# A change to a kernel

A Trainium2 kernel in Tile for eight cores. Each change is traced through the code before it is run; then its result is given, and at the end why.

## The inputs

From the reference program:

~~~python
kernel_name = 'mk_sandwich_d1_jaxref_r8_2fe901'
~~~

The reference program's inputs, by name, type and shape, before any split over the cores:

~~~text
L0_attn_x: bfloat16 [1, 2048, 128]
L0_attn_Wq: bfloat16 [128, 128]
L0_attn_Wk: bfloat16 [128, 128]
L0_attn_Wv: bfloat16 [128, 128]
L0_attn_gq: bfloat16 [8]
L0_attn_gk: bfloat16 [8]
L0_attn_Wo: bfloat16 [128, 128]
L0_attn_bo: bfloat16 [128]
L0_attn_ln_w: bfloat16 [128]
L0_attn_ln_b: bfloat16 [128]
L0_ffn_ln_gamma: bfloat16 [128]
L0_ffn_ln_beta: bfloat16 [128]
L0_ffn_router_w: bfloat16 [128, 8]
L0_ffn_gate_up_w: bfloat16 [8, 128, 1024]
L0_ffn_down_w: bfloat16 [8, 512, 128]
L0_ffn_shared_gate_up_w: bfloat16 [128, 256]
L0_ffn_shared_down_w: bfloat16 [128, 128]
~~~

## The kernel

This version passes the check below.

~~~python
import math
import numpy as np
import concourse.bass as bass
import concourse.tile as tile
from concourse import mybir
F32 = mybir.dt.float32
BF16 = mybir.dt.bfloat16
F16 = mybir.dt.float16
ACT = mybir.ActivationFunctionType
ALU = mybir.AluOpType
AX = mybir.AxisListType
NCORES = 8
D = 128
H = 16
HD = 8
TOK = 256
NT = TOK // 128
THRESH = 0.29514
SHARP = 15.0
EPS = 1e-5
E = 8
F = 512
FC = F // 128
SIG10 = 1.0 / (1.0 + math.exp(-10.0))
SIGM10 = 1.0 / (1.0 + math.exp(10.0))
ALL = [list(range(NCORES))]
GROUPS = [(0, 0), (0, 64), (1, 0), (1, 64)]
M = 64
HPM = 128 // M
def input_shard_spec():
    return {"L0_attn_x": (None, ("core_a", "core_b", "hbm"), None)}
def kernel(tc, ins, outs):
    nc = tc.nc
    out = outs[0]
    pid = nc.vector.partition_id()
    NG = len(GROUPS)
    eye = np.eye(128, dtype=np.float16)
    hm = np.zeros((128, H, 32), np.float16)
    for p in range(128):
        hm[p, p // HD, :] = 1.0
    rep = np.zeros((128, 128), np.float16)
    for p in range(128):
        rep[p % HD, p] = 1.0
    iot = np.tile(np.arange(E, dtype=np.float16), (128, 1))
    cen = (np.eye(128) - 1.0 / 128.0).astype(np.float16)
    eye_d = nc.inline_tensor(eye, name="eye_table")
    c16_d = nc.inline_tensor(np.concatenate([rep, hm.reshape(128, -1), iot, cen], axis=1), name="c16_table")
    pos = np.zeros((128, HPM), np.float32)
    for p in range(128):
        pos[p, (p // HD) % HPM] = 1.0
    c32 = np.concatenate([pos, np.full((128, 1), math.sqrt(EPS * D)), np.eye(128)[:, :2], np.ones((128, M))], axis=1).astype(np.float32)
    c32_d = nc.inline_tensor(c32, name="c32_table")
    with (
        tc.sbuf_pool(name="const", bufs=1) as cst,
        tc.sbuf_pool(name="work", bufs=2) as wk,
        tc.sbuf_pool(name="sig", bufs=7) as sgp,
        tc.psum_pool(name="ps_s", bufs=3) as ps_s,
        tc.psum_pool(name="ps_m", bufs=1) as ps_m,
        tc.sbuf_pool(name="gath", bufs=1) as gp,
        tc.manual_schedule(engines={mybir.EngineType.PE, mybir.EngineType.Activation, mybir.EngineType.DVE, mybir.EngineType.Pool}),
    ):
        x_sb = cst.tile([128, NT, D], BF16, name="x_sb")
        nc.sync.dma_start(out=x_sb[:], in_=ins["L0_attn_x"][0].rearrange("(n p) d -> p n d", p=128))
        ident = cst.tile([128, 128], F16, name="ident")
        nc.scalar.dma_start(out=ident[:], in_=eye_d[:])
        wall = cst.tile([128, 3, D], BF16, name="wall")
        nc.sync.dma_start(out=wall[:, 1, :], in_=ins["L0_attn_Wk"][:, :])
        nc.scalar.dma_start(out=wall[:, 0, :], in_=ins["L0_attn_Wq"][:, :])
        lnwb = cst.tile([128, 2], BF16, name="lnwb")
        nc.sync.dma_start(out=lnwb[:, 0:1], in_=ins["L0_attn_ln_w"][:].rearrange("(p o) -> p o", o=1))
        nc.sync.dma_start(out=lnwb[:, 1:2], in_=ins["L0_attn_ln_b"][:].rearrange("(p o) -> p o", o=1))
        consts = cst.tile([128, 256 + H * 32 + E], F16, name="consts")
        nc.sync.dma_start(out=consts[:], in_=c16_d[:])
        nc.sync.dma_start(out=wall[:, 2, :], in_=ins["L0_attn_Wv"][:, :])
        rep_t = consts[0:HD, 0:128]
        hmask = consts[:, 128 : 128 + H * 32].rearrange("p (h q) -> p h q", h=H)
        iota = consts[:, 128 + H * 32 : 128 + H * 32 + E]
        cen_t = consts[:, 128 + H * 32 + E :]
        g8 = cst.tile([HD, 2], BF16, name="g8")
        nc.gpsimd.dma_start(out=g8[:, 0:1], in_=ins["L0_attn_gq"][:].rearrange("(p o) -> p o", o=1))
        nc.gpsimd.dma_start(out=g8[:, 1:2], in_=ins["L0_attn_gk"][:].rearrange("(p o) -> p o", o=1))
        mhalf = cst.tile([128, 1], F32, name="mhalf")
        nc.gpsimd.memset(mhalf[:], -0.5)
        ones = cst.tile([128, 512], F16, name="ones")
        nc.vector.memset(ones[:], 1.0)
        mine = gp.tile([128, 2 * TOK], F16, name="mine")
        every = gp.tile([128, NCORES, 2 * TOK], F16, name="every")
        fin = gp.tile([128, NT, D], BF16, name="fin")
        evs = [gp.tile([M, NCORES, D], BF16, name=f"ev{g}") for g, (n, p0) in enumerate(GROUPS)]
        ccm = tc.collective(replica_groups=ALL, shared_outs=[every[:]] + [e[:] for e in evs], sems=1 + NG)
        cc = ccm.__enter__()
        warm = wk.tile([128, 1], F32, name="warm")
        nc.scalar.activation(out=warm[:], in_=ones[:, 0:1], func=ACT.Sqrt)
        idle_ps = ps_m.tile([128, 512], F32, name="idle_ps", tag="acc")
        def keep_warm(k, ps=None):
            for _ in range(k):
                nc.tensor.matmul(idle_ps[:] if ps is None else ps, lhsT=ones[:, 0:128], rhs=ones[:], start=True, stop=True, skip_group_check=True)
        keep_warm(7)
        st = wk.tile([128, NT, 6], F32, name="st")
        mv = cst.tile([128, NT, 2], F32, name="mv")
        xch = wk.tile([128, NT, D], F16, name="xch")
        for n in range(NT):
            nc.vector.bn_stats(out=st[:, n, :], in_=x_sb[:, n, :])
        for n in range(NT):
            nc.vector.bn_aggr(out=mv[:, n, :], in_=st[:, n, :])
        va = wk.tile([128, 2, NT], F32, name="va")
        nc.vector.tensor_scalar(out=va[:, 1, :], in0=mv[:, :, 1], scalar1=1.0 + EPS, scalar2=EPS * EPS, op0=ALU.mult, op1=ALU.add)
        nc.vector.tensor_scalar(out=va[:, 0, :], in0=mv[:, :, 1], scalar1=EPS, scalar2=None, op0=ALU.add)
        sd = wk.tile([128, 2, NT], F32, name="sd")
        nc.scalar.activation(out=sd[:], in_=va[:], func=ACT.Sqrt)
        rs = cst.tile([128, 2, NT], F32, name="rs")
        nc.vector.reciprocal(out=rs[:], in_=sd[:])
        for n in range(NT):
            nc.vector.tensor_scalar(out=xch[:, n, :], in0=x_sb[:, n, :], scalar1=mv[:, n, 0:1], scalar2=rs[:, 1, n : n + 1], op0=ALU.subtract, op1=ALU.mult)
        rv = wk.tile([128, NT], F32, name="rv")
        nc.vector.tensor_tensor(out=rv[:], in0=rs[:, 0, :], in1=sd[:, 1, :], op=ALU.mult)
        xT_ps = ps_s.tile([128, NT, 128], F16, name="xT_ps", tag="s")
        xT = wk.tile([128, NT, 128], F16, name="xT")
        xTs = wk.tile([128, NT, 128], F16, name="xTs")
        for n in range(NT):
            nc.tensor.transpose(xT_ps[:, n, :], xch[:, n, :], ident[:])
        keep_warm(1)
        for n in range(NT):
            nc.vector.tensor_scalar(out=xTs[:, n, :], in0=xT_ps[:, n, :], scalar1=lnwb[:, 0:1], scalar2=lnwb[:, 1:2], op0=ALU.mult, op1=ALU.add)
        nc.scalar.copy(out=xT[:], in_=xT_ps[:])
        qk_ps = ps_s.tile([128, NT, 512], F32, name="qk_ps", tag="s")
        for n in range(NT):
            nc.tensor.matmul(qk_ps[:, n, 0 : 2 * D], lhsT=xTs[:, n, :], rhs=wall[:, 0:2, :], start=True, stop=True)
        vg_ps = ps_s.tile([128, 2, 512], F32, name="vg_ps", tag="s")
        for n in range(NT):
            nc.tensor.matmul(vg_ps[:, 0, n * D : (n + 1) * D], lhsT=xT[:, n, :], rhs=wall[:, 2, :], start=True, stop=True)
        nc.tensor.matmul(vg_ps[:, 0, NT * D : NT * D + 2], lhsT=rep_t, rhs=g8[:], start=True, stop=True)
        gcol = cst.tile([128, 2], F32, name="gcol")
        keep_warm(4)
        qT = cst.tile([128, TOK], F16, name="qT")
        sq = wk.tile([128, NT, 2 * H, HD], F32, name="sq")
        ss = wk.tile([128, NT, 2 * H], F32, name="ss")
        nrm = wk.tile([128, NT, 2 * H], F32, name="nrm")
        rn = wk.tile([128, NT, 2 * H], F32, name="rn")
        qkh = wk.tile([128, NT, 2 * H, HD], F16, name="qkh")
        dummy = wk.tile([128, 1], F32, name="dummy")
        qmg = [cst.tile([128, H, M], F16, name=f"qm{g}") for g, (n, p0) in enumerate(GROUPS)]
        def make_qm(g, h0, h1):
            n, p0 = GROUPS[g]
            m = M
            a = m // 32
            nc.vector.tensor_tensor(
                out=qmg[g][:, h0:h1, :].rearrange("p h (a q) -> p h a q", q=32),
                in0=qT[:, n * 128 + p0 : n * 128 + p0 + m].rearrange("p (o a q) -> p o a q", o=1, q=32).to_broadcast([128, h1 - h0, a, 32]),
                in1=hmask[:, h0:h1, :].unsqueeze(2).to_broadcast([128, h1 - h0, a, 32]),
                op=ALU.mult,
            )
        v_sb = wk.tile([128, NT, D], F32, name="v_sb")
        bd = cst.tile([128, 2, H, HD], F16, name="bd")
        def l2_scale(n):
            nc.vector.scalar_tensor_tensor(
                out=qkh[:, n],
                in0=rn[:, n, :].unsqueeze(2).to_broadcast([128, 2 * H, HD]),
                scalar=1e12,
                in1=qk_ps[:, n, 0 : 2 * D].rearrange("p (h d) -> p h d", d=HD),
                op0=ALU.min,
                op1=ALU.mult,
            )
        def l2_transpose(n):
            qkT_ps = (ps_s if n else ps_m).tile([128, 2, 128], F16, name="qkT_ps", tag="s" if n else "m")
            for t in (0, 1):
                nc.tensor.transpose(qkT_ps[:, t, :], qkh[:, n, t * H : (t + 1) * H, :].rearrange("p h d -> p (h d)"), ident[:])
            return qkT_ps
        def l2_copy(n, qkT_ps):
            nc.vector.tensor_copy(out=qT[:, n * 128 : (n + 1) * 128], in_=qkT_ps[:, 0, :])
            nc.vector.tensor_copy(out=mine[:, n * 128 : (n + 1) * 128], in_=qkT_ps[:, 1, :])
        for n in range(NT):
            nc.scalar.activation(out=sq[:, n].rearrange("p a b -> p (a b)"), in_=qk_ps[:, n, 0 : 2 * D], func=ACT.Square)
            nc.vector.tensor_reduce(out=ss[:, n, :], in_=sq[:, n], axis=AX.X, op=ALU.add)
        nc.scalar.copy(out=gcol[:], in_=vg_ps[:, 0, NT * D : NT * D + 2])
        for n in range(NT):
            nc.scalar.activation(out=nrm[:, n, :], in_=ss[:, n, :], func=ACT.Sqrt)
        nc.scalar.activation(out=dummy[:], in_=nrm[:, NT - 1, 0:1], func=ACT.Sigmoid)
        for n in range(NT):
            nc.vector.reciprocal(out=rn[:, n, :], in_=nrm[:, n, :])
            l2_scale(n)
        t_ps = [l2_transpose(n) for n in range(NT)]
        keep_warm(2)
        l2_copy(0, t_ps[0])
        make_qm(0, 0, 8)
        make_qm(0, 8, 16)
        l2_copy(1, t_ps[1])
        make_qm(1, 0, 8)
        make_qm(1, 8, 16)
        for n in range(NT):
            nc.scalar.activation(out=v_sb[:, n, :], in_=vg_ps[:, 0, n * D : (n + 1) * D], func=ACT.Copy, scale=rv[:, n : n + 1])
        for t in (1, 0):
            nc.gpsimd.tensor_scalar(out=bd[:, t], in0=hmask[:, :, 0:HD], scalar1=gcol[:, t : t + 1], scalar2=None, op0=ALU.mult)
        flags = {"started": False}
        accs = {}
        kv = [mine] + [None] * (NCORES - 1)
        def unit_list(g, js):
            m = M
            kts = [(j, n) for j in js for n in range(NT)]
            cols = [(j, n, c) for j, n in kts for c in range(0, H * m, 512)]
            return [(g, cols[i : i + 2]) for i in range(0, len(cols), 2)]
        def emit_s(u):
            g, cols = u
            ps = ps_s.tile([128, 2, 512], F32, name="s_ps", tag="s")
            q = qmg[g][:].rearrange("p h q -> p (h q)")
            for k, (j, n, c) in enumerate(cols):
                nc.tensor.matmul(ps[:, k, :], lhsT=kv[j][:, n * 128 : (n + 1) * 128], rhs=q[:, c : c + 512], start=True, stop=True)
            return ps
        def emit_sig(ps):
            sg = sgp.tile([128, 2, 512], F16, name="sg")
            nc.scalar.activation(out=sg[:], in_=ps[:], func=ACT.Sigmoid, bias=-SHARP * THRESH, scale=SHARP)
            return sg
        def emit_av(u, sg):
            g, cols = u
            m = M
            w = HD * (128 // m)
            acc = accs["acc"]
            for k, (j, n, c) in enumerate(cols):
                for b in range(4):
                    i = c // 128 + b
                    nc.tensor.matmul(
                        acc[:, g, i * w : (i + 1) * w],
                        lhsT=sg[:, k, b * 128 : (b + 1) * 128],
                        rhs=kv[j][:, TOK + n * 128 + i * w : TOK + n * 128 + (i + 1) * w],
                        start=not flags["started"],
                        stop=True,
                        skip_group_check=True,
                    )
                    flags["started"] = True
        EARLY = 4
        sched = []
        for g in range(EARLY):
            sched += [(u, False) for u in unit_list(g, [0])]
        NEARLY = len(sched)
        for g in range(NG):
            us = unit_list(g, range(0 if g >= EARLY else 1, NCORES))
            sched += [(u, i == len(us) - 1) for i, u in enumerate(us)]
        pend = []
        def push_s(i):
            u, last = sched[i]
            pend.append((u, emit_sig(emit_s(u)), last))
        push_s(0)
        push_s(1)
        for n in range(NT):
            nc.tensor.matmul(vg_ps[:, 1, n * D : (n + 1) * D], lhsT=mine[:, n * 128 : (n + 1) * 128], rhs=bd[:, 1].rearrange("p h d -> p (h d)"), start=True, stop=True)
        nc.vector.tensor_tensor(out=mine[:, TOK:], in0=vg_ps[:, 1, 0 : NT * D], in1=v_sb[:].rearrange("p n d -> p (n d)"), op=ALU.mult)
        inc = cc.remote_dma_broadcast_einops(every[:], mine[:], remote_sem=cc.sems[0], repeat="R p f -> S p R f")
        cc.wait_inc(cc.sems[0], inc, acquire=[every[:]])
        accs["acc"] = ps_m.tile([128, NG, D], F32, name="acc", tag="acc")
        make_qm(2, 0, H)
        make_qm(3, 0, H)
        for i in range(2, NEARLY):
            push_s(i)
            if len(pend) > 3:
                pu, psg, pl = pend.pop(0)
                emit_av(pu, psg)
        last_copy = None
        for j in range(1, NCORES):
            t = cst.tile([128, 2 * TOK], F16, name=f"kv{j}")
            last_copy = nc.vector.tensor_copy(out=t[:], in_=every[:, bass.ds((pid + j) % NCORES, 1), :].rearrange("p o f -> p (o f)"))
            kv[j] = t
        def later(d):
            tc.add_manual_dep(d.ins, last_copy.ins.name, mybir.DependencyInfo(mybir.DependencyClass.Sync, mybir.DependencyReason.DATA), reason="after the gather")
        def load(shape, src, name, dt=BF16):
            t = cst.tile(shape, dt, name=name)
            later(nc.sync.dma_start(out=t[:], in_=src))
            return t
        wo = load([128, D], ins["L0_attn_Wo"][:, :], "wo")
        c32_t = load([128, HPM + 3 + M], c32_d[:], "c32", F32)
        bob = load([128, D], ins["L0_attn_bo"][:].partition_broadcast(128), "bob")
        gbb = cst.tile([128, 2], BF16, name="gbb")
        later(nc.sync.dma_start(out=gbb[:, 0:1], in_=ins["L0_ffn_ln_gamma"][:].rearrange("(p o) -> p o", o=1)))
        later(nc.sync.dma_start(out=gbb[:, 1:2], in_=ins["L0_ffn_ln_beta"][:].rearrange("(p o) -> p o", o=1)))
        rw = load([128, E], ins["L0_ffn_router_w"][:, :], "rw")
        sgu = load([128, 256], ins["L0_ffn_shared_gate_up_w"][:, :], "sgu")
        sdn = load([128, D], ins["L0_ffn_shared_down_w"][:, :], "sdn")
        guw = cst.tile([128, E, 2 * F], BF16, name="guw")
        dnw = cst.tile([128, E, FC, D], BF16, name="dnw")
        for e in range(E):
            later(nc.sync.dma_start(out=guw[:, e, :], in_=ins["L0_ffn_gate_up_w"][e]))
            later(nc.sync.dma_start(out=dnw[:, e, :, :], in_=ins["L0_ffn_down_w"][e].rearrange("(c p) d -> p c d", p=128)))
        gMg = []
        xc = cst.tile([128, NT, D], F32, name="xc")
        var1 = cst.tile([128, NT], F32, name="var1")
        boc = cst.tile([128, D + 1], F32, name="boc")
        woc = cst.tile([128, D], F16, name="woc")
        bo16 = cst.tile([2, D + 1], F16, name="bo16")
        acc = accs["acc"]
        todo = []
        TO = {
            ("PE", "DVE"): 0.2, ("PE", "ACT"): 0.2, ("ACT", "PE"): 0.18, ("ACT", "DVE"): 0.15, ("DVE", "PE"): 0.16, ("DVE", "ACT"): 0.14,
            ("DVE", "DVE"): 0.12, ("POOL", "DVE"): 0.08, ("ACT", "POOL"): 0.05, ("ACT", "ACT"): 0.05,
        }
        class Tile:
            def __init__(self):
                self.readers = []
                self.t = None
        class Op:
            def __init__(self, eng, dur, prio, fn, deps=(), ring=None, bank=None, reads=(), acc=None, reserve=0, after=0.0, kind=None):
                self.eng, self.dur, self.prio, self.fn = eng, dur, prio, fn
                self.deps = list(deps)
                self.ring, self.bank, self.acc, self.reserve, self.after, self.kind = ring, bank, acc, reserve, after, kind
                self.start = self.end = None
                for t in reads:
                    t.readers.append(self)
                todo.append(self)
        class Done:
            def __init__(self, eng, end):
                self.eng, self.end, self.start = eng, end, end
        def T(*args, **kw):
            return wk.tile(*args, bufs=1, **kw)
        def f_xc():
            for n in range(NT):
                nc.vector.tensor_scalar(out=xc[:, n, :], in0=x_sb[:, n, :], scalar1=mv[:, n, 0:1], scalar2=None, op0=ALU.subtract)
            nc.vector.tensor_scalar(out=var1[:], in0=mv[:, :, 1], scalar1=1.0 + EPS, scalar2=1.0 + EPS + EPS * EPS, op0=ALU.mult, op1=ALU.add)
        def f_wo():
            wom = wk.tile([128, 2], F32, name="wom")
            nc.vector.tensor_reduce(out=wom[:, 0:1], in_=wo[:], axis=AX.X, op=ALU.add)
            nc.vector.tensor_reduce(out=wom[:, 1:2], in_=bob[:], axis=AX.X, op=ALU.add)
            nc.vector.tensor_scalar(out=wom[:], in0=wom[:], scalar1=1.0 / D, scalar2=None, op0=ALU.mult)
            nc.vector.tensor_scalar(out=woc[:], in0=wo[:], scalar1=wom[:, 0:1], scalar2=None, op0=ALU.subtract)
            nc.vector.tensor_scalar(out=boc[:, 0:D], in0=bob[:], scalar1=wom[:, 1:2], scalar2=None, op0=ALU.subtract)
            nc.vector.tensor_copy(out=boc[:, D:], in_=c32_t[:, HPM : HPM + 1])
        def f_bo():
            nc.vector.tensor_copy(out=bo16[:], in_=boc[0:2])
            bo32 = wk.tile([2, D + 1], F32, name="bo32")
            nc.vector.tensor_tensor(out=bo32[:], in0=boc[0:2], in1=bo16[:], op=ALU.subtract)
            nc.vector.tensor_scalar(out=bo32[:], in0=bo32[:], scalar1=c32_t[0:2, HPM + 2 : HPM + 3], scalar2=None, op0=ALU.mult)
            nc.vector.scalar_tensor_tensor(out=bo16[:], in0=bo16[:], scalar=c32_t[0:2, HPM + 1 : HPM + 2], in1=bo32[:], op0=ALU.mult, op1=ALU.add)
        o_xc = Op("DVE", 0.5, 5, f_xc)
        o_wo = Op("DVE", 1.3, 5, f_wo, after=4.5)
        o_bo = Op("DVE", 1.2, 5, f_bo, [o_wo])
        def gate_ops(g):
            n, p0 = GROUPS[g]
            b, v = Tile(), {}
            def mm():
                v["ps"] = ps_m.tile([128, M], F32, name="gt_ps", tag="m")
                nc.tensor.matmul(v["ps"][:], lhsT=bd[:, 0].rearrange("p h d -> p (h d)"), rhs=qT[:, n * 128 + p0 : n * 128 + p0 + M], start=True, stop=True)
            def mask():
                gM = cst.tile([128, HPM, M], F32, name=f"gM{g}")
                for hh in range(HPM):
                    nc.vector.tensor_scalar(out=gM[:, hh, :], in0=v["ps"][:], scalar1=c32_t[:, hh : hh + 1], scalar2=None, op0=ALU.mult)
                gMs[g] = gM
            gMs = gM_of
            o = Op("PE", 0.05, 4, mm, [o_bo], bank=b)
            return Op("DVE", 0.4, 5, mask, [o], reads=[b])
        gM_of = {}
        o_gM = [gate_ops(g) for g in range(NG)]
        o_s, o_sig, o_av, last_av = [], [], [], {}
        st = {}
        def unit_ops(i):
            u, last = sched[i]
            r = Tile()
            def fs():
                st["s", i] = emit_s(u)
            def fsig():
                st["g", i] = emit_sig(st.pop(("s", i)))
            o_s.append(Op("PE", 0.53, 3, fs, o_s[-1:], ring=r, kind="S"))
            deps = [o_s[-1]] + o_sig[-1:]
            if len(o_sig) + len(pend) >= 7:
                deps.append(o_av[len(o_sig) + len(pend) - 7])
            o_sig.append(Op("ACT", 0.904, 3, fsig, deps, reads=[r], kind="sig"))
            o_av.append(Op("PE", 0.2, 5, lambda: emit_av(u, st.pop(("g", i))), [o_sig[-1], o_av[-1]], acc="w", reserve=int(last), kind="av"))
            if last:
                last_av[u[0]] = o_av[-1]
        for k, (u, sg, last) in enumerate(pend):
            o_av.append(Op("PE", 0.2, 5, lambda u=u, sg=sg: emit_av(u, sg), [Done("ACT", 0.3 + 0.904 * k)] + o_av[-1:], acc="w", kind="av"))
        for i in range(NEARLY, len(sched)):
            unit_ops(i)
        be = 128 // M
        batches = [[E]] + [list(range(i, i + be)) for i in range(0, E, be)]
        NB = len(batches)
        ws = [len(es) * (FC if es[0] < E else 1) * M for es in batches]
        def rest(g):
            tail = g == NG - 1
            n, p0 = GROUPS[g]
            m = M
            P = slice(p0, p0 + m)
            pc = 1.0 - 0.1 * g
            pm = 3.0 + 0.3 * g
            v = {}
            def f_cg():
                v["cg"] = T([128, D], F16, name="cg", tag=f"cg{g}")
                nc.vector.tensor_copy(out=v["cg"][:], in_=acc[:, g, :])
                nc.vector.memset(acc[:, g, 0:m], 0.0)
            def f_cT():
                v["cT_ps"] = ps_m.tile([128, 128], F16, name="cT_ps", tag="m")
                nc.tensor.transpose(v["cT_ps"][:], v["cg"][:], ident[:])
            def f_gm():
                v["cT"] = T([128, HPM, m], F16, name="cT", tag=f"cT{g}")
                nc.vector.tensor_tensor(out=v["cT"][:], in0=v["cT_ps"][:].rearrange("p (a b) -> p a b", a=HPM), in1=gM_of[g][:], op=ALU.mult)
            def f_amm():
                v["s"] = T([128, 2], F32, name="s12", tag=f"s12{g}")
                v["junk"] = T([128, 2, D + 1], F32, name="junk", tag=f"junk{g}")
                a_ps = v["a"] = v["a_ps"] = ps_m.tile([128, D + 1], F32, name="a_ps", tag="m")
                if tail:
                    nc.tensor.matmul(a_ps[P, :], lhsT=ones[0:2, 0:m], rhs=bo16[:], start=True, stop=False)
                for hh in range(HPM):
                    nc.tensor.matmul(a_ps[P, 0:D], lhsT=v["cT"][:, hh, :], rhs=woc[:], start=hh == 0 and not tail, stop=hh == HPM - 1)
            def f_a():
                a = v["a"] = T([128, D + 1], F32, name="a", tag=f"a{g}")
                nc.gpsimd.memset(a[P, D:], math.sqrt(EPS * D))
                nc.vector.tensor_tensor(out=a[P, 0:D], in0=v["a_ps"][P, 0:D], in1=boc[P, 0:D], op=ALU.add)
            def f_s1():
                a, s = v["a"], v["s"]
                if tail:
                    nc.scalar.activation(out=v["junk"][P, 0], in_=a[P], func=ACT.Square, scale=1.0 / math.sqrt(D), accum_out=s[P, 0:1])
                else:
                    nc.vector.scalar_tensor_tensor(out=v["junk"][P, 0], in0=a[P], scalar=1.0 / D, in1=a[P], op0=ALU.mult, op1=ALU.mult, accum_out=s[P, 0:1])
            def f_s2():
                nc.vector.scalar_tensor_tensor(
                    out=v["junk"][P, 1, 0:D], in0=v["a"][P, 0:D], scalar=2.0 * (1.0 + EPS) / D, in1=xc[P, n, :], op0=ALU.mult, op1=ALU.mult, accum_out=v["s"][P, 1:2]
                )
            def f_r1():
                v["r1"] = T([128, 1], F32, name="r1", tag=f"r1{g}")
                nc.gpsimd.tensor_tensor(out=v["r1"][P], in0=v["s"][P, 0:1], in1=mhalf[P], op=ALU.pow)
            def f_v2():
                r1 = v["r1"]
                v2 = v["v2"] = T([128, 2], F32, name="v2", tag=f"v2{g}")
                nc.vector.scalar_tensor_tensor(out=v2[P, 0:1], in0=r1[P], scalar=-EPS * (1.0 + EPS), in1=v["s"][P, 1:2], op0=ALU.mult, op1=ALU.add)
                nc.vector.scalar_tensor_tensor(out=v2[P, 1:2], in0=v2[P, 0:1], scalar=r1[P], in1=var1[P, n : n + 1], op0=ALU.mult, op1=ALU.add)
            def f_r2():
                v["r2"] = T([128, 1], F32, name="r2", tag=f"r2{g}")
                nc.gpsimd.tensor_tensor(out=v["r2"][P], in0=v["v2"][P, 1:2], in1=mhalf[P], op=ALU.pow)
            def f_x1c():
                v["x1c"] = T([128, D], F32, name="x1c", tag=f"x1c{g}")
                nc.vector.scalar_tensor_tensor(out=v["x1c"][P], in0=v["a"][P, 0:D], scalar=v["r1"][P], in1=xc[P, n, :], op0=ALU.mult, op1=ALU.add)
            def f_xb():
                v["xb"] = T([128, D], F16, name="xb", tag=f"xb{g}")
                nc.vector.tensor_scalar(out=v["xb"][P], in0=v["x1c"][P], scalar1=v["r2"][P], scalar2=None, op0=ALU.mult)
            def f_bTmm():
                v["bT_ps"] = ps_m.tile([128, 128], F16, name="bT_ps", tag="m")
                nc.tensor.transpose(v["bT_ps"][:, :m], v["xb"][P], ident[P, p0 : p0 + m])
            def f_bT():
                v["bT"] = T([128, 128], F16, name="bT", tag=f"bT{g}")
                nc.vector.tensor_scalar(out=v["bT"][:, :m], in0=v["bT_ps"][:, :m], scalar1=gbb[:, 0:1], scalar2=gbb[:, 1:2], op0=ALU.mult, op1=ALU.add)
            def f_l():
                l_ps = ps_m.tile([128, 256], F32, name="l_ps", tag="m")
                v["l_ps"] = l_ps[:, 0:E]
                nc.tensor.matmul(v["l_ps"][P], lhsT=v["bT"][:, :m], rhs=rw[:], start=True, stop=True)
                gu = gus[0] = l_ps[:, 128:256].rearrange("p (a q) -> p a q", a=2)
                for i in range(2):
                    nc.tensor.matmul(gu[:, i, :], lhsT=sgu[:, i * 128 : (i + 1) * 128], rhs=v["bT"][:, :m], start=True, stop=True)
            def f_mx():
                v["mx"] = T([128, 8], F32, name="mx", tag=f"mx{g}")
                nc.vector.max(out=v["mx"][P], in_=v["l_ps"][P])
            def f_ix():
                ix = T([128, 8], mybir.dt.uint32, name="ix", tag=f"ix{g}")
                nc.vector.max_index(out=ix[P], in_max=v["mx"][P], in_values=v["l_ps"][P])
                e12 = v["e12"] = T([128, 3, E], F32, name="e12", tag=f"e12{g}")
                nc.vector.tensor_tensor(
                    out=e12[P, 0:2], in0=iota[P].unsqueeze(1).to_broadcast([m, 2, E]), in1=ix[P, 0:2].unsqueeze(2).to_broadcast([m, 2, E]), op=ALU.is_equal
                )
                nc.vector.tensor_tensor(out=e12[P, 2], in0=e12[P, 0], in1=e12[P, 1], op=ALU.subtract)
            def f_w2():
                mx = v["mx"]
                w2 = v["w2"] = T([128, 1], F32, name="w2", tag=f"w2{g}")
                nc.scalar.activation(out=w2[P], in_=mx[P, 1:2], func=ACT.Sigmoid, bias=mx[P, 0:1], scale=-1.0)
            def f_cm():
                v["comb"] = T([128, E], F16, name="comb", tag=f"comb{g}")
                e12 = v["e12"]
                nc.vector.scalar_tensor_tensor(out=v["comb"][P], in0=e12[P, 2], scalar=v["w2"][P], in1=e12[P, 1], op0=ALU.mult, op1=ALU.add)
            def f_cb():
                cb = v["cb"] = ps_m.tile([128, 512], F32, name="cb", tag="m")
                for e in range(E):
                    nc.tensor.matmul(
                        cb[:, e * m : (e + 1) * m], lhsT=v["comb"][P, e : e + 1].to_broadcast([m, 128]), rhs=ident[P, p0 : p0 + m], start=True, stop=True
                    )
            e0 = E // 2 if tail else 0
            def f_cbs():
                v["cbs"] = T([128, e0, m], F16, name="cbs")
                nc.scalar.copy(out=v["cbs"][:].rearrange("p e q -> p (e q)"), in_=v["cb"][:, : e0 * m])
            def f_combT():
                v["combT"] = T([128, E, m], F16, name="bTc", tag=f"bTc{g}")
                nc.vector.tensor_tensor(
                    out=v["combT"][:, e0:],
                    in0=v["cb"][:, e0 * m : E * m].rearrange("p (e q) -> p e q", q=m),
                    in1=v["bT"][:, :m].rearrange("p (o q) -> p o q", o=1).to_broadcast([128, E - e0, m]),
                    op=ALU.mult,
                )
            gus, gks, gcs, ps, sgs, hs = {}, {}, {}, {}, {}, {}
            bk = [Tile() for _ in range(6)]
            cg = Op("DVE", 0.28, 0, f_cg, [last_av[g]], acc="r", reserve=-1)
            cT = Op("PE", 0.07, 1, f_cT, [cg], bank=bk[0])
            gm = Op("DVE", 0.2, pc, f_gm, [cT, o_gM[g]], reads=[bk[0]])
            amm = Op("PE", 0.25 if tail else 0.13, 1, f_amm, [gm], bank=bk[1])
            a = amm if tail else Op("DVE", 0.2, pc, f_a, [amm], reads=[bk[1]])
            s1 = Op("ACT" if tail else "DVE", 0.25 if tail else 0.2, pc, f_s1, [a, amm], reads=[bk[1]] if tail else [])
            s2 = Op("DVE", 0.2, pc, f_s2, [a, amm] + ([s1] if tail else []), reads=[bk[1]] if tail else [])
            r1 = Op("POOL", 0.5, 0, f_r1, [s1])
            v2 = Op("DVE", 0.33, pc, f_v2, [r1, s2])
            x1c = Op("DVE", 0.27, pc + 0.05, f_x1c, [r1, v2], reads=[bk[1]] if tail else [])
            r2 = Op("POOL", 0.5, 0, f_r2, [v2])
            xb = Op("DVE", 0.2, pc, f_xb, [r2, x1c])
            bTm = Op("PE", 0.05, 1, f_bTmm, [xb], bank=bk[2])
            bT = Op("DVE", 0.22, pc, f_bT, [bTm], reads=[bk[2]])
            lm = Op("PE", 0.14, 1, f_l, [bT], bank=bk[3])
            mx = Op("DVE", 0.08, pc, f_mx, [lm], reads=[bk[3]])
            ix = Op("DVE", 0.45, pc, f_ix, [mx], reads=[bk[3]])
            w2 = Op("ACT", 0.19, 0, f_w2, [mx])
            cm = Op("DVE", 0.08, pc, f_cm, [ix, w2])
            cb = Op("PE", 0.27, 1, f_cb, [cm], bank=bk[4])
            combT = Op("DVE", 0.33 if tail else 0.6, pc, f_combT, [cb], reads=[bk[4]])
            if tail:
                cbs = Op("ACT", 0.27, 0, f_cbs, [cb], reads=[bk[4]])
            def gu_mm(k, half):
                if not half:
                    gus[k] = ps_s.tile([128, 2, 512], F32, name="gu_ps", tag="s")
                for i, e in enumerate(batches[k]):
                    for f in range(FC):
                        o = (i * FC + f) * m
                        w0 = half * F + f * 128
                        rhs = v["combT"][:, e, :m] if half and e >= e0 else v["bT"][:, :m]
                        nc.tensor.matmul(gus[k][:, half, o : o + m], lhsT=guw[:, e, w0 : w0 + 128], rhs=rhs, start=True, stop=True)
            def act_copy(k, half):
                gks[k, half] = T([128, ws[k]], BF16 if half else F16, name="gk", tag=f"gk{g}{k}{half}")
                nc.scalar.copy(out=gks[k, half][:, : ws[k]], in_=gus[k][:, half, : ws[k]])
            parts = [[k] for k in range(NB)] if tail else [list(range(0, 1 + NB // 2)), list(range(1 + NB // 2, NB))]
            part_of, off, wp = {}, {}, []
            for i, part in enumerate(parts):
                o = 0
                for k in part:
                    part_of[k], off[k] = i, o
                    o += ws[k]
                wp.append(o)
            def cut(ts, k):
                return ts[part_of[k]][:, off[k] : off[k] + ws[k]]
            def clip_part(k):
                i, w = part_of[k], ws[k]
                if i not in gcs:
                    gcs[i] = T([128, wp[i]], F16, name="gc", tag=f"gc{g}{i}")
                    ps[i] = T([128, wp[i]], BF16, name="p", tag=f"p{g}{i}")
                src = gks[k, 0][:, :w] if (k, 0) in gks else gus[k][:, 0, :w]
                nc.vector.tensor_scalar(out=cut(gcs, k), in0=src, scalar1=-10.0, scalar2=10.0, op0=ALU.max, op1=ALU.min)
            def sigma(i):
                sgs[i] = T([128, wp[i]], F16, name="sgm", tag=f"sgm{g}{i}")
                nc.scalar.activation(out=sgs[i][:], in_=gcs[i][:], func=ACT.Sigmoid)
            def p_part(k):
                w = ws[k]
                nc.vector.tensor_tensor(out=cut(ps, k), in0=cut(gcs, k), in1=gks[k, 1][:, :w] if (k, 1) in gks else gus[k][:, 1, :w], op=ALU.mult)
            def weigh(i):
                (k,) = parts[i]
                a = batches[k][0]
                sv = sgs[i][:].rearrange("p (e f q) -> p e f q", f=FC, q=m)
                nc.vector.tensor_tensor(out=sv, in0=sv, in1=v["cbs"][:, a : a + be].unsqueeze(2).to_broadcast([128, be, FC, m]), op=ALU.mult)
            def h_part(i):
                hs[i] = T([128, wp[i]], BF16, name="h", tag=f"h{g}{i}")
                nc.vector.tensor_tensor(out=hs[i][:], in0=ps[i][:], in1=sgs[i][:], op=ALU.mult)
            yT_ps = acc[:, g, 0:m]
            def y_mm(k):
                es = batches[k]
                nf = FC if es[0] < E else 1
                for i, e in enumerate(es):
                    for f in range(nf):
                        o = (i * nf + f) * m
                        nc.tensor.matmul(
                            yT_ps, lhsT=dnw[:, e, f, :] if e < E else sdn[:], rhs=cut(hs, k)[:, o : o + m], start=False, stop=True, skip_group_check=True
                        )
            ys, prev, gcd, pd, sgd = [], [], {}, {}, {}
            for k in range(NB):
                r = Tile() if k else bk[3]
                c0, c1 = (g, k, 0) in BY_ACT, (g, k, 1) in BY_ACT
                big = k > 0
                late = tail and big and batches[k][0] >= e0
                if not big:
                    gt = lm
                elif late:
                    gt = Op("PE", 0.27, 2, lambda k=k: gu_mm(k, 0), [bT] + prev, ring=r, kind="gu")
                else:
                    up_in = [] if tail else [combT]
                    gt = Op("PE", 0.53, 2, lambda k=k: (gu_mm(k, 0), gu_mm(k, 1)), [bT] + prev + up_in, ring=r, kind="gu")
                prev = [gt] if big else []
                src = gt
                if c0:
                    src = Op("ACT", 0.48, 2, lambda k=k: act_copy(k, 0), [gt], reads=[r])
                gcd[k] = Op("DVE", (0.2 if c0 else 0.6) if big else 0.14, pm if big else pc, lambda k=k: clip_part(k), [src] if big else [src, ix], reads=[] if c0 else [r])
                up = gt
                if late:
                    up = Op("PE", 0.27, 1.8, lambda k=k: gu_mm(k, 1), [combT, gt, src if c0 else gcd[k]])
                if c1:
                    up = Op("ACT", 0.48, 2, lambda k=k: act_copy(k, 1), [up], reads=[r])
                pd[k] = Op("DVE", (0.34 if c1 else 0.6) if big else 0.14, pm + 0.1 if big else pc, lambda k=k: p_part(k), [gcd[k], up], reads=[] if c1 else [r])
                if late:
                    r.readers.append(up)
                part = parts[part_of[k]]
                if all(kk in pd for kk in part):
                    i = part_of[k]
                    n1 = wp[i] / 512
                    sg = Op("ACT", 0.09 + 0.43 * n1, 1, lambda i=i: sigma(i), [gcd[kk] for kk in part])
                    if tail and big and not late:
                        sg = Op("DVE", 0.34, pm - 0.05, lambda i=i: weigh(i), [sg, cbs])
                    h = Op("DVE", 0.07 + 0.27 * n1, pm - 0.1, lambda i=i: h_part(i), [pd[kk] for kk in part] + [sg])
                    for kk in part:
                        ys.append(Op("PE", 0.27 if kk else 0.04, 4, lambda kk=kk: y_mm(kk), [h, cg] + ys[-1:], acc="w", reserve=int(len(ys) == NB - 1)))
            def f_yT():
                v["yT"] = T([128, 128], F16, name="yT", tag=f"yT{g}")
                nc.vector.tensor_copy(out=v["yT"][:, :m], in_=yT_ps)
            slot = g == NG - 2
            def f_fmm():
                if slot:
                    nc.vector.memset(acc[:, 0, :], 0.0)
                    v["f_ps"] = acc[:, 0, :]
                    return
                f_ps = v["f_ps"] = ps_m.tile([128, D + 1], F32, name="f_ps", tag="m")
                if tail:
                    nc.tensor.matmul(f_ps[P, D:], lhsT=c32_t[0:1, HPM + 3 :], rhs=c32_t[0:1, HPM : HPM + 1], start=True, stop=True, skip_group_check=True)
            def f_fmm2():
                nc.tensor.matmul(v["f_ps"][P, 0:D], lhsT=v["yT"][:, :m], rhs=cen_t, start=not slot, stop=True, skip_group_check=True)
            def f_f():
                f = v["f"] = T([128, D + 1], F32, name="f", tag=f"f{g}")
                nc.gpsimd.memset(f[P, D:], math.sqrt(EPS * D))
                nc.vector.tensor_copy(out=f[P, 0:D], in_=v["f_ps"][P, 0:D])
            def f_s3():
                s3 = v["s3"] = T([128, 1], F32, name="s3", tag=f"s3{g}")
                junk2 = T([128, D + 1], F32, name="junk2", tag=f"junk2{g}")
                if tail:
                    f = v["f"] = v["f_ps"]
                    nc.scalar.activation(out=junk2[P], in_=f[P], func=ACT.Square, scale=1.0 / math.sqrt(D), accum_out=s3[P])
                else:
                    f = v["f"]
                    nc.vector.scalar_tensor_tensor(out=junk2[P], in0=f[P], scalar=1.0 / D, in1=f[P], op0=ALU.mult, op1=ALU.mult, accum_out=s3[P])
            def f_r3():
                v["r3"] = T([128, 1], F32, name="r3", tag=f"r3{g}")
                nc.gpsimd.tensor_tensor(out=v["r3"][P], in0=v["s3"][P], in1=mhalf[P], op=ALU.pow)
            def f_xr():
                v["xr"] = T([128, D], F32, name="xr", tag=f"xr{g}")
                nc.vector.tensor_scalar(out=v["xr"][P], in0=v["x1c"][P], scalar1=mv[P, n, 0:1], scalar2=None, op0=ALU.add)
            def f_fin():
                nc.vector.scalar_tensor_tensor(out=fin[P, n, :], in0=v["f"][P, 0:D], scalar=v["r3"][P], in1=v["xr"][P], op0=ALU.mult, op1=ALU.add)
            def f_out():
                ev = evs[g]
                k = cc.remote_dma_broadcast_einops(ev[:], fin[P, n, :], remote_sem=cc.sems[1 + g], repeat="R p f -> S p R f")
                cc.wait_inc(cc.sems[1 + g], k, acquire=[ev[:]])
                nc.sync.dma_start(out=out[0].rearrange("(r t) d -> t r d", r=NCORES)[n * 128 + p0 : n * 128 + p0 + m], in_=ev[:])
            yT = Op("DVE", 0.13, 0.5, f_yT, [ys[-1]], acc="r", reserve=0 if slot else -1)
            if slot:
                fm = Op("DVE", 0.15, 4, f_fmm, [yT_of[0], cg], acc="r")
                fm2 = Op("PE", 0.12, 0, f_fmm2, [yT, fm], acc="w")
                f = Op("DVE", 0.2, 0.5, f_f, [fm2], acc="r", reserve=-1)
            else:
                fm = Op("PE", 0.05, 1, f_fmm, [ys[-1]], bank=bk[5])
                fm2 = Op("PE", 0.12, 1, f_fmm2, [yT, fm])
            yT_of[g] = yT
            if tail:
                s3 = Op("ACT", 0.25, 0, f_s3, [fm2], reads=[bk[5]])
            else:
                if not slot:
                    f = Op("DVE", 0.2, 3, f_f, [fm2], reads=[bk[5]])
                s3 = Op("DVE", 0.2, 3, f_s3, [f])
            r3 = Op("POOL", 0.5, 1, f_r3, [s3])
            xr = Op("DVE", 0.2, 4.5, f_xr, [x1c])
            o_fin = Op("DVE", 0.27, 3, f_fin, [r3, xr], reads=[bk[5]] if tail else [])
            Op("POOL", 1.0, 2, f_out, [o_fin])
        BY_ACT = {(2, 3, 0), (2, 4, 0), (3, 1, 0), (3, 2, 0), (3, 3, 0), (3, 4, 0), (3, 2, 1)}
        yT_of = {}
        for g in range(NG):
            rest(g)
        free = {"PE": 0.0, "ACT": 2.1, "DVE": 0.2, "POOL": 0.0}
        rings = []
        for k in range(3):
            t = Tile()
            t.readers.append(Done("ACT", 0.3 + 0.904 * k))
            rings.append(t)
        banks = [Tile()]
        state = {"pe": 0.0, "dve": 0.0, "res": 0, "since": 9, "nsig": len(o_sig)}
        def ready(o):
            t = o.after
            for d in o.deps:
                if d.end is None:
                    return None
                t = max(t, d.end + TO.get((d.eng, o.eng), 0.0))
            for tile, pool, back in ((o.ring, rings, 3), (o.bank, banks, 1)):
                if tile is not None:
                    for d in pool[-back].readers:
                        if d.end is None:
                            return None
                        t = max(t, d.end + 0.1)
            if o.acc == "w":
                if state["res"] and o.prio:
                    return None
                t = max(t, state["dve"] + 0.17)
            elif o.acc == "r":
                t = max(t, state["pe"] + 0.2)
            if o.kind == "gu" and state["since"] < 2 and state["nsig"] > 0:
                return None
            return t
        order = []
        while todo:
            best = {}
            for o in todo:
                t = ready(o)
                if t is None:
                    continue
                t = max(t, free[o.eng])
                best.setdefault(o.eng, []).append((t, o))
            pick = None
            for eng, c in best.items():
                t0, o0 = min(c, key=lambda x: (x[0], x[1].prio))
                t1, o1 = min([x for x in c if x[0] <= t0 + 0.4 * o0.dur], key=lambda x: (x[1].prio, x[0]))
                if pick is None or t1 < pick[0]:
                    pick = (t1, o1)
            t, o = pick
            o.start, o.end = t, t + o.dur
            free[o.eng] = o.end
            todo.remove(o)
            order.append(o)
            if o.ring is not None:
                rings.append(o.ring)
                state["since"] = 0 if o.kind == "gu" else state["since"] + 1
            if o.bank is not None:
                banks.append(o.bank)
            if o.kind == "sig":
                state["nsig"] -= 1
            if o.acc == "w":
                state["pe"] = max(state["pe"], o.end)
            elif o.acc == "r":
                state["dve"] = max(state["dve"], o.end)
            state["res"] += o.reserve
        for o in sorted(order, key=lambda o: o.start):
            o.fn()
        ccm.__exit__(None, None, None)
~~~

## The check

Each version is built for the chip and then run in the instruction-level simulator with its race detector on. The run must end, and the outputs must be finite and agree with the reference within bounds. A version can fail by a data race, a semaphore race, a deadlock, NaN or inf, wrong values, a read of memory that it has not written, or a refusal by the build. The simulator fills memory that was never written with NaN and refuses most reads of bytes that still belong to an earlier tile. Tile gives a tile its slot at its first write; tiles of one tag take their slots in the order in which the code first writes them, while other ready work may be reordered; a deadlock over slots is found when the kernel is built.

## Change 1, to the kernel above

~~~diff
--- before.py
+++ after.py
@@ -512,6 +512,10 @@
                         w0 = half * F + f * 128
                         rhs = v["combT"][:, e, :m] if half and e >= e0 else v["bT"][:, :m]
                         nc.tensor.matmul(gus[k][:, half, o : o + m], lhsT=guw[:, e, w0 : w0 + 128], rhs=rhs, start=True, stop=True)
+            def shared_copy():
+                gk = T([128, 2, m], F16, name="gsh", tag=f"gsh{g}")
+                nc.scalar.copy(out=gk[:], in_=gus[0])
+                gks[0, 0], gks[0, 1] = gk[:, 0, :], gk[:, 1, :]
             def act_copy(k, half):
                 gks[k, half] = T([128, ws[k]], BF16 if half else F16, name="gk", tag=f"gk{g}{k}{half}")
                 nc.scalar.copy(out=gks[k, half][:, : ws[k]], in_=gus[k][:, half, : ws[k]])
@@ -571,15 +575,17 @@
                     gt = Op("PE", 0.53, 2, lambda k=k: (gu_mm(k, 0), gu_mm(k, 1)), [bT] + prev + up_in, ring=r, kind="gu")
                 prev = [gt] if big else []
                 src = gt
-                if c0:
+                if tail and not big:
+                    up = src = Op("ACT", 0.17, 0.5, shared_copy, [gt], reads=[r])
+                elif c0:
                     src = Op("ACT", 0.48, 2, lambda k=k: act_copy(k, 0), [gt], reads=[r])
-                gcd[k] = Op("DVE", (0.2 if c0 else 0.6) if big else 0.14, pm if big else pc, lambda k=k: clip_part(k), [src] if big else [src, ix], reads=[] if c0 else [r])
-                up = gt
+                gcd[k] = Op("DVE", (0.2 if c0 else 0.6) if big else 0.14, pm if big or tail else pc, lambda k=k: clip_part(k), [src] if big else [src, ix], reads=[] if c0 or tail and not big else [r])
+                up = src if tail and not big else gt
                 if late:
                     up = Op("PE", 0.27, 1.8, lambda k=k: gu_mm(k, 1), [combT, gt, src if c0 else gcd[k]])
                 if c1:
                     up = Op("ACT", 0.48, 2, lambda k=k: act_copy(k, 1), [up], reads=[r])
-                pd[k] = Op("DVE", (0.34 if c1 else 0.6) if big else 0.14, pm + 0.1 if big else pc, lambda k=k: p_part(k), [gcd[k], up], reads=[] if c1 else [r])
+                pd[k] = Op("DVE", (0.34 if c1 else 0.6) if big else 0.14, pm + 0.1 if big or tail else pc, lambda k=k: p_part(k), [gcd[k], up], reads=[] if c1 or tail and not big else [r])
                 if late:
                     r.readers.append(up)
                 part = parts[part_of[k]]
@@ -653,8 +659,11 @@
             Op("POOL", 1.0, 2, f_out, [o_fin])
         BY_ACT = {(2, 3, 0), (2, 4, 0), (3, 1, 0), (3, 2, 0), (3, 3, 0), (3, 4, 0), (3, 2, 1)}
         yT_of = {}
-        for g in range(NG):
+        for g in range(NG - 1):
             rest(g)
+        warm_ps = []
+        warm_on = Op("PE", 0.01, 2.5, lambda: warm_ps.append(ps_s.tile([128, 2, 512], F32, name="warm_ps", tag="s")), o_s[-1:], ring=Tile(), kind="warm")
+        rest(NG - 1)
         free = {"PE": 0.0, "ACT": 2.1, "DVE": 0.2, "POOL": 0.0}
         rings = []
         for k in range(3):
@@ -696,7 +705,7 @@
             pick = None
             for eng, c in best.items():
                 t0, o0 = min(c, key=lambda x: (x[0], x[1].prio))
-                t1, o1 = min([x for x in c if x[0] <= t0 + 0.4 * o0.dur], key=lambda x: (x[1].prio, x[0]))
+                t1, o1 = min([x for x in c if x[0] <= t0 + (0.4 if o0.prio - x[1].prio > 0.9 else 0.1) * o0.dur], key=lambda x: (x[1].prio, x[0]))
                 if pick is None or t1 < pick[0]:
                     pick = (t1, o1)
             t, o = pick
@@ -716,6 +725,14 @@
             elif o.acc == "r":
                 state["dve"] = max(state["dve"], o.end)
             state["res"] += o.reserve
+        pe, ring_left = 0.0, 3
         for o in sorted(order, key=lambda o: o.start):
+            if o.eng == "PE":
+                if warm_ps and ring_left > 0 and o.ring is None:
+                    for _ in range(int(0.5 * (o.start - pe) / 0.055)):
+                        nc.tensor.matmul(warm_ps[0][:, 0, 0:128], lhsT=ones[:, 0:128], rhs=ones[:, 0:128], start=True, stop=True, skip_group_check=True)
+                pe = o.end
+            if warm_ps and o.ring is not None:
+                ring_left -= 1
             o.fn()
         ccm.__exit__(None, None, None)
~~~

### Trace

1. The hunks.
 - `shared_copy`: new SBUF tile `gk` [128, 2, 64] F16, tag `gsh3`. ScalarE copies `gus[0]`, a slice of `l_ps` (ps_m tag "m"), and fills `gks[0, 0]` and `gks[0, 1]`.
 - Loop over k: for tail and k=0, an ACT op with `reads=[r]`, where r is `bk[3]`. `gcd[0]` and `pd[0]` follow it, drop their `reads`, and take priority `pm`.
 - `warm_on`: a ring op allocating `warm_ps` [128, 2, 512] F32 from ps_s tag "s".
 - The pick window becomes 0.4 or 0.1 of the duration, depending on priority.
 - The emission loop adds filler matmuls into `warm_ps[0][:, 0, 0:128]`, bounded by `ring_left`.

2. Shared copy, shapes. `gus[0] = l_ps[:, 128:256].rearrange("p (a q) -> p a q", a=2)` is [128, 2, 64], and `gk` is the same. `ws[0]` = 1·1·64 = 64, so `gks[0,0][:, :w]` takes all of `gk[:, 0, :]`. Only g=3 builds this op, so the new tag costs 256 bytes per partition. ScalarE may read PSUM and write SBUF. The gate is clipped to ±10 afterwards and the F16 rounding matches the F16 copy `act_copy` makes for half 0. The up half was BF16 there and is F16 here, which is finer for moderate values.

3. Who writes those bytes? `f_l` writes `gu[:, 0, :]` and `gu[:, 1, :]`, 64 columns each, on all 128 partitions with `start=True`. The new op depends on `gt = lm`. `clip_part` depends on `[src, ix]` and `p_part` on `[gcd[k], up]` with `up = src`. The later line `up = src if tail and not big else gt` keeps it. The dictionary entries therefore exist before either lambda runs, since emission sorts by start and each dependency ends before its dependent starts.

4. Does ScalarE reading `l_ps` while VectorE runs `f_mx` and `f_ix` on the same bank collide? The Trainium skill's PSUM page says two engines reading one bank and quadrant at once raise an error. Here both access one tile, and Tile orders any same-bank pair of different engines within a tensor. That order follows the emission order, in which `w2` on ACT comes after `mx` and needs nothing later, so no cycle arises from it.

5. Is `l_ps` still held when `cb` takes the single "m" slot? `cb` has `bank=bk[4]`, and `ready` demands an end for every reader of `banks[-1]`, here `bk[3]`: `mx`, `ix` and now the shared copy. All three are emitted before `cb`. `clip_part` and `p_part` no longer touch the bank for the tail, so losing their `reads` loses nothing. For g=0..2 the expression `c0 or tail and not big` is false at k=0, and the old `[r]` remains.

6. Ring positions. `o_s[-1:]` is the last score unit, since `rest` adds none. `warm_on` waits in `ready` for the readers of `rings[-3]`, then is appended with no readers. With group 2's gate batches already placed, the ring continues warm, k1, k2, k3, k4 of group 3. The model lets k3 reuse warm freely, and k4 waits for k1's readers (`act_copy` and `p_part`).

7. Where do the fillers stop? When the warm op is processed, `warm_ps` is still empty, so no filler is issued and `ring_left` stays 3; then `o.fn()` fills the list. Next ring op: no filler because `o.ring is None` fails, `ring_left` 2. Second: 1. Third: 0, before its `fn`. From there no filler is emitted. In the ring as step 6 has it, the third ring op is the one that reuses warm's slot, so every warm write precedes it on TensorE, whose matmuls complete in program order.

8. The tile gets its slot at its first write, not at `warm_on`. Could a gate tile be written in between and shift the ring, so that a reuse unknown to the model blocks TensorE? Group 3's k1 needs `bT`, which lies behind its last `av`, `cg`, `cT`, `amm`, two pow steps and `bTm`. Those are non-ring PE ops separated by gaps well over 0.11, for example about 0.5 plus 0.5 before `bTm`. At 0.5·1.0/0.055 that gives about 9 fillers, so warm is written before k1.

9. The remaining variant is a group 2 batch starting right after `warm_on`. Then the slots run g2, warm, k1, k2, with k2 reusing that g2 tile. Group 2 is not tail, so its batch is not `late`; its readers are DVE and ACT ops with no TensorE op to come, and they are placed long before k2 in ordinary progress. In this variant k2 brings `ring_left` to 0, still before k3 takes warm's slot. A `late` tile, whose `up` matmul comes later on TensorE, is only k3 or k4, and neither is reused. No cycle is found.

10. What about the previous tenant of warm's slot? It is a score tile read by a sigmoid. That sigmoid depends only on earlier matmuls and on the `av` seven units back, all emitted earlier. A filler may stall TensorE on ACT but cannot close a loop.

11. Fillers and accumulation. They write their own two-bank tile with `start=True`, which clears `has_written` only in that bank; `acc`, whose `y_mm` uses `start=False`, lies in another pool. The `amm` group opens and closes in one `fn`, so no filler falls inside it. `ones` is [128, 512] F16, fully set, so both operands are legal. Nothing reads the warm tile. PSUM stays at 3·2 + 1 + 1 = 8 banks.

12. The pick window. The candidate `o0` always satisfies its own bound, so the list is never empty. Could reordering expose a dependency the model lacks? `xc` and `var1` are read by `f_s2` and `f_v2` without `o_xc` in their deps. `o_xc` is ready at 0 and DVE is free at 0.2, while `o_wo` has `after=4.5` and every other DVE op waits on later work, so it is emitted first. `boc`, `woc` and `bo16` are reached through `gm`, `o_gM` and `o_bo`. For `acc`, `y_mm` lists `cg`, and the slot memset lists `yT_of[0]`.

13. Can the list scheduler stall with no pick? `kind="warm"` raises `since` like a score op, and the gate condition lapses when `nsig` reaches 0. Sigmoids wait only on scores and old `av` ops. The `reserve` sums are unchanged.

14. Weighing. The riskiest new access is the warm tile's write near the reuse of its slot. `if warm_ps and o.ring is not None: ring_left -= 1` closes it, since it ends the fillers at the third ring op. The copy of `gus[0]` is held by `reads=[r]`. A slot deadlock from a shifted first write remains a small doubt. The forecast is a pass.

Verdict before the run: it passes the check (chance of passing: 88 in 100).

### Result

The version passed the check.

## Why change 1 passed

A near version deadlocked:

~~~text
concourse.bass_interp.DeadlockException: Deadlock detected!
Tile gu_ps_1882 (needed by I-1883, InstMatmult from kernel.py::514) is waiting for a slot of tag 's' of pool 'ps_s' (bufs=3); all of that tag's slots are held by gu_ps_1834, gu_ps_1862, warm_ps_1713.
If the tiles on a line above must be live at the same time, raise bufs= for their tag or give some of them another tag.
Core 0, ins I-1884, InstMatmult from kernel.py::514 deadlocked waiting for instruction I-1883, InstMatmult from kernel.py::514 to start in instruction I-1884
Core 0, ins I-1885, InstMatmult from kernel.py::514 deadlocked waiting for instruction I-1884, InstMatmult from kernel.py::514 to start in instruction I-1885
[cut]
~~~

From that version to this one:

~~~diff
--- before.py
+++ after.py
@@ -729,5 +729,5 @@
         for o in sorted(order, key=lambda o: o.start):
             if o.eng == "PE":
-                if warm_ps and ring_left and o.ring is None:
+                if warm_ps and ring_left > 0 and o.ring is None:
                     for _ in range(int(0.5 * (o.start - pe) / 0.055)):
                         nc.tensor.matmul(warm_ps[0][:, 0, 0:128], lhsT=ones[:, 0:128], rhs=ones[:, 0:128], start=True, stop=True, skip_group_check=True)
~~~

The place most easily broken is the slot of `warm_ps`, one of three under tag "s". Tile frees a slot only after all its tile's accessors, and here `tc.manual_schedule` lists PE, so TensorE's matmuls keep the order in which they are written. So no filler into `warm_ps[0][:, 0, 0:128]` may be emitted once a gate tile that needs that slot is being written.

`if warm_ps and o.ring is not None: ring_left -= 1` counts 3, 2, 1, 0 over the three ring ops after the warm op. A fourth gives -1. This version tests `ring_left > 0`, so fillers stay off.

The near version tested `ring_left`, and -1 is true in Python, so fillers could start again before later ring-free PE ops. The message fits: `gu_ps_1882` waits while `gu_ps_1834`, `gu_ps_1862` and `warm_ps_1713` hold all three slots. Likely these are group 3's first three gate batches, k3 waiting for warm. Warm's release needs the resumed fillers, which stand behind k3's matmuls on TensorE. That is a cycle; the message names the holders but not the late fillers. The rule comes from the code and the message. The one differing test removes the late fillers, and with them the cycle.

On a chip. No chip run of this version is shown, and a pass in the simulator leaves that open.

The trace in hindsight. Step 7 decided it: fillers end at the third ring op. It did not spell out that the count goes to -1 afterwards, where `> 0` matters. Step 14 is false where it says that `if warm_ps and o.ring is not None: ring_left -= 1` closes the risk: the near version has that same decrement and deadlocked, so it takes the test `ring_left > 0` as well.

Step 1 is false in giving both ops priority `pm`: `gcd[0]` takes `pm`, but `pd[0]` takes `pm + 0.1`. Step 8's "Those are non-ring PE ops" holds only for `av`, `cT`, `amm` and `bTm`; `cg` is a DVE op and the pow steps are POOL ops. Neither slip changes a conclusion.

Step 10 is false in "depends only on earlier matmuls and on the `av` seven units back", and step 13 in "Sigmoids wait only on scores and old `av` ops": `deps = [o_s[-1]] + o_sig[-1:]` adds the previous sigmoid. That sigmoid is earlier too, so neither conclusion changes.

Step 10's "It is a score tile" and step 8's gaps are guesses about the schedule. The pass settles the slot-deadlock doubt left in step 14 for the order built; that order is not printed, so whether it is step 9's variant is not shown.

To carry over. When filler matmuls write a tile from a rotating PSUM tag, count the later tiles of that tag and check that the stop test stays off for every later count, negative ones included.
